# A change to a kernel

A Trainium2 kernel in raw Bass. Each change is traced through the code before it is run; then its result is given, and at the end why.

## The inputs

The reference program's inputs, by name, type and shape:

~~~text
x: float32 [4, 512, 1024]
ctx_4096: float32 [4, 64, 1024]
g_xattn: float32 [1]
g_ffn: float32 [1]
L0_xattn_Wq: float32 [1024, 4096]
L0_xattn_bq: float32 [4096]
L0_xattn_Wkv: float32 [1024, 2048]
L0_xattn_bkv: float32 [2048]
L0_xattn_Wo: float32 [4096, 1024]
L0_xattn_bo: float32 [1024]
L0_ffn_w12: float32 [2048, 1024]
L0_ffn_b12: float32 [2048]
L0_ffn_w3: float32 [1024, 1024]
L0_ffn_b3: float32 [1024]
~~~

## The kernel

This version passes the check below. Parts that the changes do not touch are left out, as marked.

~~~python
from contextlib import ExitStack
import numpy as np
import concourse.bass as bass
from concourse import mybir
F32 = mybir.dt.float32
F32R = mybir.dt.float32r
ALU = mybir.AluOpType
ACT = mybir.ActivationFunctionType
AX = mybir.AxisListType
P = 128
BATCH, SEQ, HID = 4, 512, 1024
KEYS = 64
HEADS, GROUPS, HDIM = 32, 8, 128
GH = HEADS // GROUPS
T = SEQ // P
SG = 4
SH = HEADS // SG
NK = SH * KEYS
KC = NK // P
MC = HID // P
# ... lines 21 to 26 left out
PAIRS = BATCH // 2
HALF = 512
KVJ = 2 * GROUPS
EPS = 1e-5
# ... lines 31 to 46 stand in the diff
    return 2 * b + 2 if b < BATCH - 1 else 2 * BATCH - 1
def key_turns(sg):
    return [("M", sg, h, c) for h in range(SH) for c in range(MC // 2)]
def value_turns(sg):
    return [("V", sg, k, half, u, pair) for k in range(KC) for half in range(2) for u in range(2)
            for pair in range(PAIRS)]
def token_turns(which, b, t):
    return [(which, b, t, half) for half in range(2)]
# ... lines 55 to 58 left out
def with_bias(turns):
    out = []
    for turn in turns:
        if turn[3] == 0 and turn[2] % GH == 0:
            out.append(("C", turn[1] * SH // GH + turn[2] // GH))
        out.append(turn)
    return out
def mixed(some, others):
    out, i = [], 0
    for n, turn in enumerate(some):
        while i * len(some) < n * len(others):
            out.append(others[i])
            i += 1
        out += with_bias([turn])
# ... lines 73 to 79 stand in the diff
            parts[n, part] = mixed(keys[:m], values[:v])
            keys, values = keys[m:], values[v:]
# ... lines 82 to 88 stand in the diff
        return "L2", b - 1, at - 3
    first = n - (SG * T - 2)
    b, t = divmod(first, SG * T)
# ... lines 92 to 94 left out
def bank_turns():
    order, place = [], {}
    def put(turn, on):
        order.append(turn)
        place[turn] = on
# ... lines 100 to 106 stand in the diff
            for tokens in token_turns("L1", 0, turn[2] // 2):
                put(tokens, n % 5)
                n += 1
    for k in range(NS + 2):
        for i, turn in enumerate(WOVEN.get((k, 0), ())):
            put(turn, (3, 4, 0, 1, 2)[i % 5])
# ... lines 113 to 118 left out
        for i, turn in enumerate(WOVEN.get((k, 1), ())):
# ... lines 120 to 125 left out
        for turn in out_turns(p):
            put(turn, (0, 1, 3, 4)[turn[3] % 4])
# ... lines 128 to 147 stand in the diff
        ACT_TURN[_turn] = len(ACT_TURN) + 1
    if by_dve(_turn):
        DVE_TURN[_turn] = len(DVE_TURN) + 1
BEFORE = {}
_on = {}
for _turn in TURNS:
    BEFORE[_turn] = _on.get(BANK[_turn])
    _on[BANK[_turn]] = _turn
def build(nc, x, ctx_t, g_xattn, g_ffn, wq_t, bq, wkv, bkv, wo, bo, w12, b12, w3, b3, ident_in, out):
    with ExitStack() as stack:
        sem = lambda name: stack.enter_context(nc.semaphore(name))
        bank = lambda name: stack.enter_context(nc.psum_tensor(name, [P, HALF], F32))
        KB = 1024
# ... lines 161 to 163 left out
        def at(name, shape, dt, offset):
            size = 4 * int(np.prod(shape[1:]))
            assert offset + size <= SIZE, name
            return nc.alloc_sbuf_tensor_at(name, shape, dt, offset=base + offset)
# ... lines 168 to 173 left out
        m_raw = at("m_raw", [P, SH, MC, KEYS], F32, 96 * KB)
# ... lines 175 to 180 left out
        pt_hi = at("pt_hi", [P, 2, KC, P], F32R, 182 * KB)
        pt_lo = at("pt_lo", [P, 2, KC, P], F32R, 186 * KB)
        sbias = at("sbias", [P, 2, NK], F32, 190 * KB)
# ... lines 184 to 196 stand in the diff
        values_raw = at("values_raw", [P, 2, PAIRS, 3, KEYS], F32, 199 * KB)
        values_lo = at("values_lo", [P, 2, PAIRS, 3, KEYS], F32R, 199 * KB)
        wkv_hi = at("wkv_hi", [P, KV_RING, HID], F32R, 0)
# ... lines 200 to 223 left out
        top = [202 * KB]
# ... lines 225 to 237 left out
        var_eps = small("var_eps", [P, 2, T])
        rstd = small("rstd", [P, 2, T])
# ... lines 240 to 245 stand in the diff
        ps_t = [bank("ps_t0"), bank("ps_t1")]
# ... lines 247 to 253 stand in the diff
        x1_dram = nc.dram_tensor("x1_scratch", (BATCH * SEQ, HID), F32, kind="Internal").ap()
        x2_dram = nc.dram_tensor("x2_scratch", (BATCH, 2, T, P, MC, P), F32, kind="Internal").ap()
# ... lines 256 to 259 left out
        wq_v = wq_t.rearrange("(s h p) n -> s h p n", s=SG, p=P)
# ... lines 261 to 269 left out
        kv_stored = [[sem(f"kv_stored{u}{g}") for g in range(GROUPS)] for u in range(2)]
        keys_in = [sem("keys_in0"), sem("keys_in1")]
        values_in = [sem("values_in0"), sem("values_in1")]
        wq0_in = [sem(f"wq0_in{h}") for h in range(SH)]
        wq_in = [sem(f"wq_in{s}") for s in range(WQ_RING)]
        wo_in = [sem(f"wo_in{s}") for s in range(WO_RING)]
        sb_stored = sem("sb_stored")
        sbias_in = [sem("sbias_in0"), sem("sbias_in1")]
        m0_stored = [sem(f"m0_stored{s}") for s in range(M0_SLOTS)]
        m_stored = [sem(f"m_stored{s}") for s in range(M_SLOTS)]
        v_stored = [sem(f"v_stored{s}") for s in range(V_SLOTS)]
        m_in = sem("m_in")
# ... lines 282 to 295 left out
        act_turn = sem("act_turn")
# ... lines 297 to 324 left out
        m_ready = sem("m_ready")
# ... lines 326 to 333 left out
        bias_added = sem("bias_added")
        b3_added = sem("b3_added")
# ... lines 336 to 342 stand in the diff
        def wait_both(eng, turn):
            if by_dve(turn):
                eng.wait_ge(dve_turn, DVE_TURN[turn])
            if by_act(turn):
                eng.wait_ge(act_turn, ACT_TURN[turn])
        def wait_made(eng, turn):
            eng.wait_ge(w_ready, AT[turn] + 1)
        last_key = lambda sg: key_turns(sg)[-1]
        last_value = lambda sg: value_turns(sg)[-1]
        def wait_all(eng, turns):
            for counted, number, taker in ((act_turn, ACT_TURN, by_act), (dve_turn, DVE_TURN, by_dve)):
                taken = [number[turn] for turn in turns if taker(turn)]
# ... lines 355 to 365 stand in the diff
        def next_values(turn):
            _, sg, k, half, u, pair = turn
            g = value_group(sg, k) + 1
            return g if (k % 2, half, u, pair) == (1, 0, 0, 0) and g < GROUPS else None
        def loads_of(i):
            return 1 + i // SG % 2
        def key_group(sg, h):
            return sg * SH // GH + h // GH
# ... lines 374 to 377 left out
        def wait_m_stored(eng):
            for s in range(M_SLOTS):
                eng.wait_ge(m_stored[s], 16 * len(range(s, M_STORES, M_SLOTS)))
        def wait_v_stored(eng):
            for s in range(V_SLOTS):
                eng.wait_ge(v_stored[s], 16 * len(range(s, V_STORES, V_SLOTS)))
        def wait_m0_stored(eng):
            for s in range(M0_SLOTS):
                eng.wait_ge(m0_stored[s], 16 * len(range(s, SH, M0_SLOTS)))
# ... lines 387 to 389 left out
        def free_m_stage(eng, n):
            if n >= M_SLOTS:
                eng.wait_ge(m_stored[n % M_SLOTS], 16 * (n // M_SLOTS))
# ... lines 393 to 398 left out
        def _(sp):
# ... lines 400 to 412 left out
            for j in range(KV_RING, KVJ):
                wait_made(sp, ("K", j - KV_RING))
                sp.dma_start(wkv_raw[:, j % KV_RING, :], wkv[j]).then_inc(wkv_in[j % KV_RING], 16)
                n = j - KV_RING
                if n < T:
# ... lines 418 to 431 stand in the diff
                if unit < WO_UNITS:
                    wait_made(sp, turn)
                    load_wo_unit(unit)
            def load_wo_unit(unit):
                pair, u = divmod(unit, 2)
                pair, half = divmod(pair, 2)
                sg, k = divmod(pair, KC)
                sp.dma_start(wo_raw[unit % WO_RING][:, :], wo_v[sg, 2 * k + u, :, half * HALF:(half + 1) * HALF])\
                    .then_inc(wo_in[unit % WO_RING], 16)
            def load_keys(g):
                sp.wait_ge(kv_stored[0][g], 16)
                if g >= 2:
                    sg, h = divmod((g - 1) * GH - 1, SH)
                    wait_made(sp, ("M", sg, h, MC // 2 - 1))
                sp.dma_start(keys_sb[:, g % 2, :], kv_dram[0, g]).then_inc(keys_in[g % 2], 16)
            def load_values(g):
                sp.wait_ge(kv_stored[1][g], 16)
                if g >= 2:
                    sg, h = divmod((g - 1) * GH - 1, SH)
                    wait_made(sp, ("V", sg, h // 2, 1, 1, PAIRS - 1))
                source = kv_dram[1, g].rearrange("p (q u m) -> p q u m", q=PAIRS, u=2)
                sp.dma_start(values_raw[:, g % 2, :, 0:2, :], source).then_inc(values_in[g % 2], 16)
                sp.dma_start(values_raw[:, g % 2, :, 2, :], source[:, :, 0, :]).then_inc(values_in[g % 2], 16)
            def load_score_bias(i):
# ... lines 456 to 463 left out
                else:
                    to = sbias[:, i % 2, :].rearrange("p (k u m) -> p u k m", u=2, m=KEYS)
                    for u in range(2):
                        sp.dma_start(to[:, u], row.rearrange("g (h u) m -> u (g h) m", u=2)[1 - u].unsqueeze(0)
                                     .to_broadcast([P, KC, KEYS])).then_inc(sbias_in[i % 2], 16)
            def spread_bias(g):
                sp.wait_ge(dve_turn, DVE_TURN[("C", g)])
                sg, at_group = divmod(g, 2)
                sp.dma_start(sb_dram[:, sg, at_group].rearrange("b h m -> h b m"),
                             sb_out[0:GH, at_group, :].rearrange("h (b m) -> h b m", b=BATCH)).then_inc(sb_stored, 16)
# ... lines 474 to 484 left out
            for g in range(GROUPS):
                sp.wait_ge(kv_stored[0][g], 16)
# ... lines 487 to 499 stand in the diff
                        if turn[0] == "C":
# ... lines 501 to 511 stand in the diff
                                load_wo(turn)
                                if half == 1 and u == 1 and k % 2 == 1 and value_group(sg, k) + 2 < GROUPS:
# ... lines 514 to 520 left out
            for i in range(SG, NI):
                b, sg = divmod(i, SG)
# ... lines 523 to 533 stand in the diff
                load_score_bias(i)
                if b == 1:
                    sp.dma_start(v_raw[:, :, :], v1_dram[sg].rearrange("k p n -> p k n")).then_inc(v_in, 32)
                else:
                    for low in range(2):
                        rows = slice(low * KEYS, (low + 1) * KEYS)
                        u = low if b == 2 else 1 - low
                        sp.dma_start(v_raw[rows, :, :].rearrange("p k (f n) -> p k f n", f=2),
                                     v23_dram[sg, :, :, u, rows, :].rearrange("k f p n -> p k f n")).then_inc(v_in, 16)
# ... lines 543 to 595 left out
            for n in range(4 * T):
# ... lines 597 to 605 left out
                if n + RES < 4 * T:
                    _, p, half, t = out_turns(0)[n + RES]
                    load_resid(p, half, t)
            for n in range(RES):
                _, p, half, t = out_turns(1)[n]
# ... lines 611 to 614 left out
            for n in range(4 * T):
                if n < FC // 2:
                    load_w3(0, n)
                if n + RES < 4 * T:
                    _, p, half, t = out_turns(1)[n + RES]
                    load_resid(p, half, t)
        @block.gpsimd
        def _(pool):
            for j in range(KVJ):
                u, g = divmod(j, GROUPS)
                pool.wait_ge(act_turn, ACT_TURN[("K", j)])
# ... lines 626 to 633 left out
            def add_bo(b, t):
                pool.wait_ge(norm_ready, norm_turn(ln1(b), t) + 1)
                nc.gpsimd.tensor_tensor(acc[b % 2][:, t, :], acc[b % 2][:, t, :], (bo_first if b == 0 else bo_row)[:, :],
                                        ALU.add)\
                    .then_inc(bias_added, 1)
# ... lines 639 to 644 left out
            def store_x2(b, t):
                pool.wait_ge(dve_turn, DVE_TURN[("L2", b, t, 1)])
# ... lines 647 to 681 stand in the diff
            pool.wait_ge(b3_in, 16)
            nc.gpsimd.tensor_scalar(b3_row[:, :], b3_row[:, :], tanh_g[:, 1:2], None, ALU.mult)\
# ... lines 684 to 693 left out
        def _(pe):
# ... lines 695 to 713 left out
            def score_bias(turn):
# ... lines 715 to 717 left out
                pe.matmul(on(turn)[0:GH, 0:CTX], bq_sb[:, g, :], keys_sb[:, g % 2, :], start=True, stop=True)\
                    .then_inc(w_ready, 1)
# ... lines 720 to 734 stand in the diff
            def value_product(turn):
                _, sg, k, half, u, pair = turn
                unit, g = wo_unit(sg, k, half, u), value_group(sg, k)
                pe.wait_ge(values_ready, g + 1)
                pe.wait_ge(wo_ready, unit + 1)
                free_bank(turn)
                both = slice(u, u + 2)
                three_pass(on(turn)[:, :],
                           values_hi[:, g % 2, pair, both, :].rearrange("p u m -> p (u m)"),
                           values_lo[:, g % 2, pair, both, :].rearrange("p u m -> p (u m)"),
                           wo_hi[unit % WO_RING][:, :], wo_lo[unit % WO_RING][:, :], True, True).then_inc(w_ready, 1)
# ... lines 746 to 752 left out
            def transpose_tokens(which, b, t):
                q = norm_turn(ln1(b) if which == "L1" else ln2(b), t)
                pe.wait_ge(norm_ready, q + 1)
                for turn in token_turns(which, b, t):
                    half = turn[3]
                    free_bank(turn)
                    for c in range(4):
                        mm = pe.transpose(on(turn)[:, c * P:(c + 1) * P],
                                          x_norm[:, q % 2, (4 * half + c) * P:(4 * half + c + 1) * P], ident[:, :])
                    mm.then_inc(w_ready, 1)
# ... lines 763 to 787 left out
            def attend(n):
# ... lines 789 to 791 left out
                for turn in attend_turns(n):
# ... lines 793 to 797 left out
                    for k in range(KC):
                        mm = three_pass(on(turn)[:, :], pt_hi[:, n % 2, k, :], pt_lo[:, n % 2, k, :],
                                        v_hi[:, k, cols], v_lo[:, k, cols], k == 0, k == KC - 1)
                    mm.then_inc(w_ready, 1)
# ... lines 802 to 808 stand in the diff
            for n in range(NS + 2):
                if n < NS:
                    scores(n)
                for turn in WOVEN.get((n, 0), ()):
                    product(turn)
# ... lines 814 to 821 left out
            def hidden(p, f, k, u):
                n = (p * FC + f) * 2 + k
                unit = 2 * f + u
                if k == 0:
                    pe.wait_ge(w12_ready, p * 2 * FC + unit + 1)
# ... lines 827 to 833 left out
                ps = (ps_s, ps_t)[u][k]
# ... lines 835 to 838 left out
            for p in range(PASSES):
# ... lines 840 to 846 left out
                for turn in out_turns(p):
                    _, _, half, t = turn
# ... lines 849 to 859 left out
        def _(act):
# ... lines 861 to 875 left out
            def normalise(event, b, t):
                q = norm_turn(event, t)
                act.wait_ge(ln_step, (event + 1) * LN_STEPS)
                if q == T:
                    wait_m_stored(act)
                    wait_v_stored(act)
                if q >= 2:
                    before, s = divmod(q - 2, T)
                    which = [(("L1", v) if ln1(v) == before else ("L2", v)) for v in range(BATCH)
                             if before in (ln1(v), ln2(v))][0]
                    wait_made(act, (which[0], which[1], s, 1))
                nc.scalar.activation(x_norm[:, q % 2, :], acc[b % 2][:, t, :], ACT.Identity,
                                     bias=shift[:, event % 2, t:t + 1], scale=rstd[:, event % 2, t:t + 1])\
                    .then_inc(norm_ready, 1)
            def tokens_hi(which, b, t):
                for turn in token_turns(which, b, t):
                    half = turn[3]
                    wait_made(act, turn)
                    if which == "L2" and half == 0 and b * T + t >= 1:
                        act.wait_ge(x2_stored, 32 * (b * T + t))
                    if which == "L1":
                        to = x_hi[:, t, 4 * half:4 * half + 4, :]
                    else:
                        to = x2s_hi[:, 4 * half:4 * half + 4, :]
                    nc.scalar.activation(to, on(turn)[:, :].rearrange("p (c n) -> p c n", c=4), ACT.Copy)\
                        .then_inc(act_turn, 1)
            def first_key_product_out(turn):
                _, _, h, c2 = turn
                ps = on(turn)[:, :].rearrange("p (c b m) -> p c b m", c=2, b=BATCH)
# ... lines 905 to 925 stand in the diff
                n = v_store(sg, k, half, u, pair)
                stage = v_stage[n % V_SLOTS]
                wait_made(act, turn)
                if pair == 0:
                    own, other = slice(u * KEYS, (u + 1) * KEYS), slice((1 - u) * KEYS, (2 - u) * KEYS)
# ... lines 931 to 934 left out
                    nc.scalar.activation(stage[other, :], ps[other, :], ACT.Copy).then_inc(act_turn, 1)
                else:
                    free_v_stage(act, n)
                    nc.scalar.activation(stage[:, :], ps[:, :], ACT.Copy).then_inc(act_turn, 1)
            def split_values_hi(g):
                act.wait_ge(values_in[g % 2], 32 * (g // 2 + 1))
                if g >= 2:
                    sg, h = divmod((g - 1) * GH - 1, SH)
                    wait_made(act, ("V", sg, h // 2, 1, 1, PAIRS - 1))
                nc.scalar.activation(values_hi[:, g % 2, :, :, :], values_raw[:, g % 2, :, :, :], ACT.Copy)\
                    .then_inc(values_hi_ready, 1)
            def split_wo_hi(unit):
                act.wait_ge(wo_in[unit % WO_RING], 16 * (unit // WO_RING + 1))
                if unit >= WO_RING:
                    pair, u = divmod(unit - WO_RING, 2)
                    pair, half = divmod(pair, 2)
                    sg, k = divmod(pair, KC)
                    wait_made(act, ("V", sg, k, half, u, PAIRS - 1))
                nc.scalar.activation(wo_hi[unit % WO_RING][:, :], wo_raw[unit % WO_RING][:, :], ACT.Copy)\
# ... lines 954 to 974 stand in the diff
                    act.wait_ge(s_ready, i * T)
                c = slice(2 * piece, 2 * piece + 2)
                nc.scalar.activation(m_hi[:, c, :].rearrange("p c (h m) -> p c h m", h=SH),
                                     m_raw[:, :, c, :].rearrange("p h c m -> p c h m"), ACT.Copy)\
                    .then_inc(m_hi_ready, 1)
            def split_v_hi(i, half, piece):
                if i < SG:
                    wait_all(act, [turn for turn in value_turns(i) if turn[5] == 0])
# ... lines 983 to 989 left out
                nc.scalar.activation(v_hi[:, ks, cols], v_raw[:, ks, cols], ACT.Copy).then_inc(v_hi_ready, 1)
# ... lines 991 to 997 left out
            def split_w12_hi(p, n):
# ... lines 999 to 1003 left out
                nc.scalar.activation(w12_hi[p][s][:, :, :], w12_raw[p][s][:, :, :], ACT.Copy).then_inc(w12_hi_ready, 1)
            split_wkv_hi(0)
            for k in range(2):
                part = slice(k * (MC // 2), (k + 1) * (MC // 2))
                act.wait_ge(ctx_in[k], 16)
                nc.scalar.activation(ctx_hi[:, part, :], ctx_raw[:, part, :], ACT.Copy).then_inc(ctx_hi_ready, 1)
# ... lines 1010 to 1014 left out
            for j in range(KVJ):
# ... lines 1016 to 1019 left out
                    root(0)
# ... lines 1021 to 1040 stand in the diff
                    split_m_hi(i + 1, 0)
                    split_m_hi(i + 1, 1)
# ... lines 1043 to 1049 left out
                    split_m_hi(i + 1, 3)
                if n >= NS:
# ... lines 1052 to 1057 stand in the diff
                        for piece in range(2):
                            split_v_hi(i, half, piece)
                if soon:
                    normalise(ln1(soon[1]) if soon[0] == "L1" else ln2(soon[1]), soon[1], soon[2])
            def split_w3_hi(load, u, piece):
                act.wait_ge(w3_in[piece], 16 * (load + 1))
                fs = slice(2 * piece, 2 * piece + 2)
                nc.scalar.activation(w3_hi[u][:, fs, :], w3_raw[u][:, fs, :], ACT.Copy).then_inc(w3_hi_ready, 1)
# ... lines 1066 to 1112 left out
        def _(dve):
# ... lines 1114 to 1154 left out
            def tokens_lo(which, b, t):
                for turn in token_turns(which, b, t):
                    half = turn[3]
                    dve.wait_ge(act_turn, ACT_TURN[turn])
                    cs = slice(4 * half, 4 * half + 4)
                    if which == "L1":
                        to, hi = x_lo[:, t, cs, :], x_hi[:, t, cs, :]
                    else:
                        to, hi = x2s_lo[:, cs, :], x2s_hi[:, cs, :]
                    nc.vector.tensor_tensor(to, on(turn)[:, :].rearrange("p (c n) -> p c n", c=4), hi.bitcast(F32),
                                            ALU.subtract).then_inc(dve_turn, 1)
            def take_score_bias(turn):
                g = turn[1]
                wait_made(dve, turn)
                if g >= 2:
                    dve.wait_ge(sb_stored, 16 * (g - 1))
                nc.vector.tensor_copy(sb_out[0:GH, g % 2, :], on(turn)[0:GH, 0:CTX]).then_inc(dve_turn, 1)
            def first_key_product_out(turn):
                _, _, h, c2 = turn
                ps = on(turn)[:, :].rearrange("p (c b m) -> p c b m", c=2, b=BATCH)
                hi = m_hi[:, 2 * c2:2 * c2 + 2, h * KEYS:(h + 1) * KEYS]
                dve.wait_ge(act_turn, ACT_TURN[turn])
# ... lines 1177 to 1196 stand in the diff
                ps = on(turn)
                n = v_store(sg, k, half, u, pair)
                stage = v_stage[n % V_SLOTS]
                wait_made(dve, turn)
                if pair == 0:
                    own, other = slice(u * KEYS, (u + 1) * KEYS), slice((1 - u) * KEYS, (2 - u) * KEYS)
# ... lines 1203 to 1206 left out
                    nc.vector.tensor_copy(stage[other, :], ps[other, :]).then_inc(dve_turn, 1)
                else:
                    free_v_stage(dve, n)
                    nc.vector.tensor_copy(stage[:, :], ps[:, :]).then_inc(dve_turn, 1)
            def split_values_lo(g):
                dve.wait_ge(values_hi_ready, g + 1)
                nc.vector.tensor_tensor(values_lo[:, g % 2, :, :, :], values_raw[:, g % 2, :, :, :],
                                        values_hi[:, g % 2, :, :, :].bitcast(F32), ALU.subtract).then_inc(values_ready, 1)
            def split_wo_lo(unit):
                s = unit % WO_RING
                dve.wait_ge(wo_hi_ready, unit + 1)
                nc.vector.tensor_tensor(wo_lo[s][:, :], wo_raw[s][:, :], wo_hi[s][:, :].bitcast(F32), ALU.subtract)\
                    .then_inc(wo_ready, 1)
            def products_out(turns):
# ... lines 1221 to 1236 stand in the diff
                nc.vector.tensor_tensor(m_lo[:, c, :].rearrange("p c (h m) -> p c h m", h=SH),
                                        m_raw[:, :, c, :].rearrange("p h c m -> p c h m"),
                                        m_hi[:, c, :].rearrange("p c (h m) -> p c h m", h=SH).bitcast(F32),
                                        ALU.subtract).then_inc(m_ready, 1)
# ... lines 1241 to 1247 left out
            def softmax_start(n):
                i = n // T
                if n % T == 0:
                    dve.wait_ge(sbias_in[i % 2], 16 * sum(loads_of(m) for m in range(i % 2, i + 1, 2)))
# ... lines 1252 to 1297 left out
            for k in range(2):
                part = slice(k * (MC // 2), (k + 1) * (MC // 2))
# ... lines 1300 to 1304 left out
            for j in range(1, KVJ):
# ... lines 1306 to 1308 left out
                if j == 9 + T:
                    variances(0)
# ... lines 1311 to 1325 stand in the diff
                ahead = t == T - 1 and i + 1 < NI
                if ahead and i + 1 >= SG:
                    split_m_lo(i + 1, 0)
                    split_m_lo(i + 1, 1)
# ... lines 1330 to 1335 stand in the diff
                if ahead and i + 1 < SG:
                    split_m_lo(i + 1, 0)
# ... lines 1338 to 1345 left out
                    split_m_lo(i + 1, 3)
                if n >= NS:
# ... lines 1348 to 1353 stand in the diff
                products_out(WOVEN.get((n, 1), ()))
                if t == 1 and i < NI:
# ... lines 1356 to 1449 left out
~~~

## The check

Each version is built for the chip and then run in the instruction-level simulator with its race detector on. The run must end, and the outputs must be finite and agree with the reference within bounds. A version can fail by a data race, a semaphore race, a deadlock, NaN or inf, wrong values, a read of memory that it has not written, or a refusal by the build. The simulator fills memory that was never written with NaN and refuses most reads of bytes that still belong to an earlier tile.

## Change 1, to the kernel above

~~~diff
--- before.py
+++ after.py
@@ -31,16 +31,17 @@
 SCALE = 1.0 / float(np.sqrt(HDIM))
 KV_RING = 8
 KV_AHEAD = 4
-WQ_RING = 2
-WO_RING = 3
+WQ_RING = 3
+WO_RING = 4
 V_SLOTS = 4
-M_SLOTS = 2
+M_SLOTS = 4
 M0_SLOTS = 5
 W12_RING = 3
 RES = 3
-WEAVE = ((0, 8, 0, 8), (0, 8, 0, 8), (10, 4, 10, 4), (12, 4, 0, 4),
+WEAVE = ((2, 6, 2, 6), (2, 6, 2, 6), (8, 4, 8, 4), (8, 4, 0, 4),
          (5, 4, 5, 4), (5, 4, 5, 4), (4, 4, 4, 4), (4, 4, 0, 4),
          (6, 4, 6, 4), (6, 4, 6, 4), (8, 8, 0, 8), (0, 8, 0, 8))
+FIRST_VALUES = 8
 def ln1(b):
     return 0 if b == 0 else 2 * b - 1
 def ln2(b):
@@ -73,7 +74,7 @@
     return out + others[i:]
 def woven_parts():
     keys = [turn for sg in range(1, SG) for turn in key_turns(sg)]
-    values = [turn for sg in range(SG) for turn in value_turns(sg)]
+    values = [turn for sg in range(SG) for turn in value_turns(sg)][FIRST_VALUES:]
     parts = {}
     for n, (m0, v0, m1, v1) in enumerate(WEAVE):
         for part, (m, v) in enumerate(((m0, v0), (m1, v1))):
@@ -82,7 +83,7 @@
     assert not keys and not values
     return parts
 WOVEN = woven_parts()
-FIRST_KEYS = with_bias(key_turns(0))
+FIRST = with_bias(key_turns(0)[:16]) + mixed(key_turns(0)[16:], value_turns(0)[:FIRST_VALUES])
 def token_step(n):
     b, at = divmod(n, SG * T)
     if 3 <= at < 3 + T and 1 <= b < BATCH:
@@ -100,7 +101,7 @@
     for j in range(KVJ):
         put(("K", j), (0, 1, 3, 4)[j % 4])
     n = 0
-    for turn in FIRST_KEYS:
+    for turn in FIRST:
         put(turn, n % 5)
         n += 1
         if turn[0] == "M" and turn[2] % 2 == 1 and turn[3] == MC // 2 - 1:
@@ -128,20 +129,22 @@
     return order, place
 TURNS, BANK = bank_turns()
 AT = {turn: n for n, turn in enumerate(TURNS)}
-WOVEN_AT = {}
-for _n in range(len(WEAVE)):
-    for _part in range(2):
-        for _turn in WOVEN[_n, _part]:
-            if _turn[0] != "C":
-                WOVEN_AT[_turn] = len(WOVEN_AT)
 def by_act(turn):
-    if turn in WOVEN_AT:
-        return WOVEN_AT[turn] % 2 == 0
-    return turn[0] in ("K", "M", "L1", "L2")
+    if turn[0] == "V":
+        return turn not in BY_DVE
+    return turn[0] in ("K", "L1", "L2") or (turn[0] == "M" and turn[1] == 0)
 def by_dve(turn):
-    if turn in WOVEN_AT:
-        return WOVEN_AT[turn] % 2 == 1
+    if turn[0] == "V":
+        return turn in BY_DVE
     return turn[0] in ("C", "M", "L1", "L2", "A", "F")
+BY_DVE = {turn for part in WOVEN.values() if all(other[0] == "V" for other in part)
+          for turn in part if turn[5] == 1}
+def wo_units(turns):
+    out = []
+    for turn in turns:
+        if turn[0] == "V" and turn[5] == 0:
+            out.append(((turn[1] * KC + turn[2]) * 2 + turn[3]) * 2 + turn[4])
+    return out
 ACT_TURN, DVE_TURN = {}, {}
 for _turn in TURNS:
     if by_act(_turn):
@@ -184,13 +187,13 @@
         bo_row = at("bo_row", [P, HID], F32, 194 * KB)
         b3_row = at("b3_row", [P, HID], F32, 198 * KB)
         wq0_sb = at("wq0_sb", [P, SH, HID], F32, 96 * KB)
-        m0_stage = [at(f"m0_stage{s}", [P, BATCH - 1, MC, KEYS], F32, (32 + 6 * s) * KB) for s in range(M0_SLOTS)]
+        m0_stage = [at(f"m0_stage{s}", [P, MC // 2, BATCH - 1, 2, KEYS], F32, (32 + 6 * s) * KB)
+                    for s in range(M0_SLOTS)]
         bo_first = at("bo_first", [P, HID], F32, 172 * KB)
-        wq_ring = at("wq_ring", [P, WQ_RING, HID], F32, 144 * KB)
-        wo_raw = [at(f"wo_raw{s}", [P, HALF], F32, (152 + 2 * s) * KB) for s in range(WO_RING)]
-        wo_lo = [at(f"wo_lo{s}", [P, HALF], F32R, (152 + 2 * s) * KB) for s in range(WO_RING)]
-        wo_hi = [at(f"wo_hi{s}", [P, HALF], F32R, (158, 166, 180)[s] * KB) for s in range(WO_RING)]
-        m_stage = [at(f"m_stage{s}", [P, BATCH - 1, MC // 2, KEYS], F32, (160 + 3 * s) * KB) for s in range(M_SLOTS)]
+        wq_ring = [at(f"wq_ring{s}", [P, HALF], F32, (144 + 2 * s) * KB) for s in range(WQ_RING)]
+        wo_raw = [at(f"wo_raw{s}", [P, HALF], F32, (150 + 2 * s) * KB) for s in range(WO_RING)]
+        wo_lo = [at(f"wo_lo{s}", [P, HALF], F32R, (150 + 2 * s) * KB) for s in range(WO_RING)]
+        m_stage = [at(f"m_stage{s}", [P, BATCH - 1, 2, KEYS], F32, 160 * KB + 1536 * s) for s in range(M_SLOTS)]
         v_stage = [at(f"v_stage{s}", [P, HALF], F32, (168 + 2 * s) * KB) for s in range(V_SLOTS)]
         values_hi = at("values_hi", [P, 2, PAIRS, 3, KEYS], F32R, 194 * KB)
         keys_sb = at("keys_sb", [P, 2, CTX], F32, 197 * KB)
@@ -240,6 +243,8 @@
         shift = small("shift", [P, 2, T])
         row_max = small("row_max", [P, 2, SH])
         row_sum = small("row_sum", [P, 2, SH])
+        wo_hi = [at(f"wo_hi{s}", [P, HALF], F32R, (158, 166, 180)[s] * KB) for s in range(WO_RING - 1)]
+        wo_hi.append(at("wo_hi3", [P, HALF], F32R, top[0]))
         ps_w = [bank("ps_w0"), bank("ps_w1")]
         ps_o = [bank("ps_o0"), bank("ps_o1")]
         ps_s = [bank("ps_s0"), bank("ps_s1")]
@@ -247,7 +252,7 @@
         wide = ps_w + ps_t[1:] + ps_o
         on = lambda turn: wide[BANK[turn]]
         kv_dram = nc.dram_tensor("kv_scratch", (2, GROUPS, P, CTX), F32, kind="Internal").ap()
-        m_dram = nc.dram_tensor("m_scratch", (BATCH - 1, SG, P, SH, MC, KEYS), F32, kind="Internal").ap()
+        m_dram = nc.dram_tensor("m_scratch", (SG, SH, MC // 2, P, BATCH - 1, 2, KEYS), F32, kind="Internal").ap()
         v1_dram = nc.dram_tensor("v1_scratch", (SG, KC, P, HID), F32, kind="Internal").ap()
         v23_dram = nc.dram_tensor("v23_scratch", (SG, KC, 2, 2, P, HALF), F32, kind="Internal").ap()
         sb_dram = nc.dram_tensor("sb_scratch", (BATCH, SG, 2, GH, KEYS), F32, kind="Internal").ap()
@@ -336,7 +341,7 @@
         block = stack.enter_context(nc.Block())
         MP = MC // 2
         LN_STEPS = 5
-        M_STORES = (SG - 1) * SH * 2
+        M_STORES = (SG - 1) * SH * (MC // 2)
         V_STORES = SG * KC * 2 * 3
         def norm_turn(event, t):
             return event * T + t
@@ -355,11 +360,12 @@
                 if taken:
                     eng.wait_ge(counted, max(taken))
         def m_store(sg, h, c2):
-            return ((sg - 1) * SH + h) * 2 + c2 // 2
+            return ((sg - 1) * SH + h) * (MC // 2) + c2
         def v_store(sg, k, half, u, pair):
             return ((sg * KC + k) * 2 + half) * 3 + pair * (1 + u)
-        def wq_unit(sg, h):
-            return (sg - 1) * SH + h
+        def wq_unit(sg, h, c2):
+            return ((sg - 1) * SH + h) * 2 + c2 // 2
+        WQ_UNITS = (SG - 1) * SH * 2
         def wo_unit(sg, k, half, u):
             return ((sg * KC + k) * 2 + half) * 2 + u
         WO_UNITS = SG * KC * 4
@@ -418,14 +424,18 @@
                     sp.dma_start(acc[0][:, n, :], x_tiles[0, n]).then_inc(x_in[n], 16)
                 else:
                     for h in range(2 * (n - T), 2 * (n - T) + 2):
-                        sp.dma_start(wq0_sb[:, h, :], wq_v[0, h]).then_inc(wq0_in[h], 16)
+                        sp.dma_start(wq0_sb[:, (h + GH) % SH, :], wq_v[0, h]).then_inc(wq0_in[h], 16)
             sp.dma_start(bo_first[:, :], bo).then_inc(bo_in, 16)
-            def load_wq(unit):
-                sg, h = divmod(unit, SH)
-                if unit >= WQ_RING:
-                    before, m = divmod(unit - WQ_RING, SH)
-                    wait_made(sp, ("M", before + 1, m, MC // 2 - 1))
-                sp.dma_start(wq_ring[:, unit % WQ_RING, :], wq_v[sg + 1, h]).then_inc(wq_in[unit % WQ_RING], 16)
+            def load_wq(turn):
+                unit = wq_unit(*turn[1:]) + WQ_RING
+                if unit < WQ_UNITS:
+                    wait_made(sp, turn)
+                    load_wq_unit(unit)
+            def load_wq_unit(unit):
+                head, j = divmod(unit, 2)
+                sg, h = divmod(head, SH)
+                sp.dma_start(wq_ring[unit % WQ_RING][:, :], wq_v[sg + 1, h, :, j * HALF:(j + 1) * HALF])\
+                    .then_inc(wq_in[unit % WQ_RING], 16)
             def load_wo(turn):
                 _, sg, k, half, u, _ = turn
                 unit = wo_unit(sg, k, half, u) + WO_RING
@@ -487,13 +497,16 @@
                 sp.wait_ge(kv_stored[1][g], 16)
             for unit in range(WO_RING):
                 load_wo_unit(unit)
-            for turn in FIRST_KEYS:
+            for unit in range(WQ_RING):
+                load_wq_unit(unit)
+            for turn in FIRST:
                 if turn[0] == "C":
                     spread_bias(turn[1])
-                elif turn[2] % GH == GH - 1 and turn[3] == MC // 2 - 1:
-                    load_keys(key_group(0, turn[2]) + 2)
-            for unit in range(WQ_RING):
-                load_wq(unit)
+                elif turn[0] == "M":
+                    if turn[2] % GH == GH - 1 and turn[3] == MC // 2 - 1:
+                        load_keys(key_group(0, turn[2]) + 2)
+                elif turn[5] == PAIRS - 1:
+                    load_wo(turn)
             for n in range(len(WEAVE)):
                 for part in range(2):
                     for turn in WOVEN[n, part]:
@@ -501,11 +514,10 @@
                             spread_bias(turn[1])
                         elif turn[0] == "M":
                             _, sg, h, c2 = turn
-                            if c2 == MC // 2 - 1:
-                                if wq_unit(sg, h) + WQ_RING < (SG - 1) * SH:
-                                    load_wq(wq_unit(sg, h) + WQ_RING)
-                                if h % GH == GH - 1 and key_group(sg, h) + 2 < GROUPS:
-                                    load_keys(key_group(sg, h) + 2)
+                            if c2 % 2 == 1:
+                                load_wq(turn)
+                            if c2 == MC // 2 - 1 and h % GH == GH - 1 and key_group(sg, h) + 2 < GROUPS:
+                                load_keys(key_group(sg, h) + 2)
                         else:
                             _, sg, k, half, u, pair = turn
                             if pair == PAIRS - 1:
@@ -523,11 +535,14 @@
                 sp.wait_ge(m_ready, (i - 1) * MP)
                 if i == SG:
                     wait_m0_stored(sp)
+                source = m_dram[sg, :, :, :, b - 1].rearrange("h k p c m -> p h k (c m)")
+                to = m_raw[:, :, :, :].rearrange("p h (k c) m -> p h k (c m)", c=2)
                 if b % 2 == 0:
-                    sp.dma_start(m_raw[:, :, :, :], m_dram[b - 1, sg]).then_inc(m_in, 16)
+                    sp.dma_start(to, source).then_inc(m_in, 128)
                 else:
                     for u in range(2):
-                        sp.dma_start(m_raw[:, u::2, :, :], m_dram[b - 1, sg][:, 1 - u::2, :, :]).then_inc(m_in, 16)
+                        for k in range(MC // 2):
+                            sp.dma_start(to[:, u::2, k, :], source[:, 1 - u::2, k, :]).then_inc(m_in, 16)
                 sp.wait_ge(v_ready, i * 4)
                 if i == SG:
                     wait_v_stored(sp)
@@ -647,35 +662,43 @@
                 pool.dma_start(x2_dram[b, 0, t], x2s_hi[:, :, :].bitcast(F32)).then_inc(x2_stored, 16)
                 pool.dma_start(x2_dram[b, 1, t], x2s_lo[:, :, :].bitcast(F32)).then_inc(x2_stored, 16)
             scale_bo(1)
-            for h in range(SH):
-                if h % 2 == 1:
-                    add_bo(0, h // 2)
-                wait_both(pool, ("M", 0, h, MC // 2 - 1))
-                pool.dma_start(m_dram[:, 0, :, h].rearrange("b p c m -> p b (c m)"),
-                               m0_stage[h % M0_SLOTS][:, :, :, :].rearrange("p b c m -> p b (c m)"))\
-                    .then_inc(m0_stored[h % M0_SLOTS], 16)
+            def store_values(turn):
+                _, sg, k, half, u, pair = turn
+                s = v_store(sg, k, half, u, pair) % V_SLOTS
+                if pair == 1:
+                    wait_both(pool, turn)
+                    pool.dma_start(v23_dram[sg, k, half, u], v_stage[s][:, :]).then_inc(v_stored[s], 16)
+                elif u == 1:
+                    wait_both(pool, ("V", sg, k, half, 0, 0))
+                    wait_both(pool, turn)
+                    pool.dma_start(v1_dram[sg, k, :, half * HALF:(half + 1) * HALF], v_stage[s][:, :])\
+                        .then_inc(v_stored[s], 16)
+            for t in range(2):
+                add_bo(0, t)
+            for turn in FIRST:
+                if turn[0] == "V":
+                    store_values(turn)
+                elif turn[0] == "M" and turn[3] == MC // 2 - 1:
+                    h = turn[2]
+                    wait_both(pool, turn)
+                    pool.dma_start(m_dram[0, h].rearrange("k p b c m -> p k (b c m)"),
+                                   m0_stage[h % M0_SLOTS][:, :, :, :, :].rearrange("p k b c m -> p k (b c m)"))\
+                        .then_inc(m0_stored[h % M0_SLOTS], 16)
+                    if h == 3:
+                        for t in range(2, T):
+                            add_bo(0, t)
             for n in range(len(WEAVE)):
                 for part in range(2):
                     for turn in WOVEN[n, part]:
-                        if turn[0] == "M" and turn[3] % 2 == 1:
+                        if turn[0] == "M":
                             _, sg, h, c2 = turn
                             s = m_store(sg, h, c2) % M_SLOTS
-                            wait_both(pool, ("M", sg, h, c2 - 1))
                             wait_both(pool, turn)
-                            pool.dma_start(m_dram[:, sg, :, h, 2 * c2 - 2:2 * c2 + 2].rearrange("b p c m -> p b (c m)"),
-                                           m_stage[s][:, :, :, :].rearrange("p b c m -> p b (c m)"))\
+                            pool.dma_start(m_dram[sg, h, c2].rearrange("p b c m -> p (b c m)"),
+                                           m_stage[s][:, :, :, :].rearrange("p b c m -> p (b c m)"))\
                                 .then_inc(m_stored[s], 16)
-                        if turn[0] == "V":
-                            _, sg, k, half, u, pair = turn
-                            s = v_store(sg, k, half, u, pair) % V_SLOTS
-                            if pair == 1:
-                                wait_both(pool, turn)
-                                pool.dma_start(v23_dram[sg, k, half, u], v_stage[s][:, :]).then_inc(v_stored[s], 16)
-                            elif u == 1:
-                                wait_both(pool, ("V", sg, k, half, 0, 0))
-                                wait_both(pool, turn)
-                                pool.dma_start(v1_dram[sg, k, :, half * HALF:(half + 1) * HALF], v_stage[s][:, :])\
-                                    .then_inc(v_stored[s], 16)
+                        elif turn[0] == "V":
+                            store_values(turn)
             scale_bo(2)
             for t in range(T):
                 add_bo(1, t)
@@ -720,15 +743,15 @@
             def key_product(turn):
                 _, sg, h, c2 = turn
                 if sg == 0:
-                    weights, loaded, times = wq0_sb[:, h, :], wq0_in[h], 1
+                    weights, first = wq0_sb[:, (h + GH) % SH, :], 2 * c2
+                    pe.wait_ge(wq0_in[h], 16)
                 else:
-                    unit = wq_unit(sg, h)
-                    weights, loaded, times = wq_ring[:, unit % WQ_RING, :], wq_in[unit % WQ_RING], unit // WQ_RING + 1
-                if c2 == 0:
-                    pe.wait_ge(loaded, 16 * times)
+                    unit = wq_unit(sg, h, c2)
+                    weights, first = wq_ring[unit % WQ_RING], 2 * (c2 % 2)
+                    pe.wait_ge(wq_in[unit % WQ_RING], 16 * (unit // WQ_RING + 1))
                 free_bank(turn)
                 for c in range(2):
-                    n = 2 * c2 + c
+                    n = first + c
                     mm = pe.matmul(on(turn)[:, c * CTX:(c + 1) * CTX], weights[:, n * P:(n + 1) * P],
                                    keys_sb[:, key_group(sg, h) % 2, :], start=True, stop=True)
                 mm.then_inc(w_ready, 1)
@@ -802,7 +825,7 @@
             for j in range(KVJ):
                 key_value(j)
             pe.wait_ge(consts_in, 64)
-            for turn in FIRST_KEYS:
+            for turn in FIRST:
                 product(turn)
                 if turn[0] == "M" and turn[2] % 2 == 1 and turn[3] == MC // 2 - 1:
                     transpose_tokens("L1", 0, turn[2] // 2)
@@ -905,21 +928,10 @@
                 wait_made(act, turn)
                 if c2 % 2 == 0:
                     free_m0_stage(act, h)
-                    nc.scalar.activation(m0_stage[h % M0_SLOTS][:, :, 2 * c2:2 * c2 + 2, :].rearrange("p b c m -> p c b m"),
+                    nc.scalar.activation(m0_stage[h % M0_SLOTS][:, c2, :, :, :].rearrange("p b c m -> p c b m"),
                                          ps[:, :, 1:BATCH, :], ACT.Copy)
                 nc.scalar.activation(m_hi[:, 2 * c2:2 * c2 + 2, h * KEYS:(h + 1) * KEYS], ps[:, :, 0, :], ACT.Copy)\
                     .then_inc(act_turn, 1)
-            def key_product_out(turn):
-                _, sg, h, c2 = turn
-                n = m_store(sg, h, c2)
-                c = 2 * (c2 % 2)
-                ps = on(turn)[:, :].rearrange("p (c b m) -> p c b m", c=2, b=BATCH)
-                wait_made(act, turn)
-                act.wait_ge(m_ready, (sg - 1) * MP)
-                nc.scalar.activation(m_raw[:, h, 2 * c2:2 * c2 + 2, :], ps[:, :, 0, :], ACT.Copy)
-                free_m_stage(act, n)
-                nc.scalar.activation(m_stage[n % M_SLOTS][:, :, c:c + 2, :].rearrange("p b c m -> p c b m"),
-                                     ps[:, :, 1:BATCH, :], ACT.Copy).then_inc(act_turn, 1)
             def value_product_out(turn):
                 _, sg, k, half, u, pair = turn
                 ps = on(turn)
@@ -954,21 +966,16 @@
                     .then_inc(wo_hi_ready, 1)
             def products_out(turns):
                 for turn in turns:
-                    if turn[0] == "M" and by_act(turn):
-                        key_product_out(turn)
-                    elif turn[0] == "V":
+                    if turn[0] == "V":
                         if by_act(turn):
                             value_product_out(turn)
-                        _, sg, k, half, u, pair = turn
                         if next_values(turn):
                             split_values_hi(next_values(turn))
-                        if pair == 0 and wo_unit(sg, k, half, u) + 1 < WO_UNITS:
-                            split_wo_hi(wo_unit(sg, k, half, u) + 1)
             def split_m_hi(i, piece):
                 if i < SG:
                     wait_all(act, key_turns(i))
                 else:
-                    act.wait_ge(m_in, 16 * sum(loads_of(n) for n in range(SG, i + 1)))
+                    act.wait_ge(m_in, 128 * (i - SG + 1))
                 if piece < MP - 1:
                     act.wait_ge(m_used, (i - 1) * (MP - 1) + piece + 1)
                 else:
@@ -1021,20 +1028,26 @@
                 if j == 13:
                     normalise(0, 0, 0)
                     normalise(0, 0, 1)
-            for turn in key_turns(0):
-                first_key_product_out(turn)
-                if turn[2] % 2 == 1 and turn[3] == MC // 2 - 1:
-                    t = turn[2] // 2
-                    tokens_hi("L1", 0, t)
-                    if t + 2 < T:
-                        normalise(0, 0, t + 2)
             split_values_hi(0)
-            split_wo_hi(0)
+            for unit in wo_units(FIRST):
+                split_wo_hi(unit)
+            for turn in FIRST:
+                if turn[0] == "M":
+                    first_key_product_out(turn)
+                    if turn[2] % 2 == 1 and turn[3] == MC // 2 - 1:
+                        t = turn[2] // 2
+                        tokens_hi("L1", 0, t)
+                        if t + 2 < T:
+                            normalise(0, 0, t + 2)
+                else:
+                    products_out([turn])
             for n in range(NS + 2):
                 i, t = divmod(n, T)
                 soon = token_step(n + 1)
                 if soon and soon[2] == 0:
                     root(ln1(soon[1]) if soon[0] == "L1" else ln2(soon[1]))
+                for unit in wo_units(WOVEN.get((n, 0), ())):
+                    split_wo_hi(unit)
                 products_out(WOVEN.get((n, 0), ()))
                 ahead = t == T - 1 and i + 1 < NI
                 if ahead:
@@ -1052,6 +1065,8 @@
                     split_w12_hi(0, n - NS)
                 if token_step(n):
                     tokens_hi(*token_step(n))
+                for unit in wo_units(WOVEN.get((n, 1), ())):
+                    split_wo_hi(unit)
                 products_out(WOVEN.get((n, 1), ()))
                 if t == 1 and i < NI:
                     for half in range(2):
@@ -1177,20 +1192,19 @@
                 if c2 % 2 == 1:
                     free_m0_stage(dve, h)
                     nc.vector.tensor_copy(
-                        m0_stage[h % M0_SLOTS][:, :, 2 * c2:2 * c2 + 2, :].rearrange("p b c m -> p c b m"),
+                        m0_stage[h % M0_SLOTS][:, c2, :, :, :].rearrange("p b c m -> p c b m"),
                         ps[:, :, 1:BATCH, :])
                 nc.vector.tensor_tensor(m_lo[:, 2 * c2:2 * c2 + 2, h * KEYS:(h + 1) * KEYS], ps[:, :, 0, :],
                                         hi.bitcast(F32), ALU.subtract).then_inc(dve_turn, 1)
             def key_product_out(turn):
                 _, sg, h, c2 = turn
                 n = m_store(sg, h, c2)
-                c = 2 * (c2 % 2)
                 ps = on(turn)[:, :].rearrange("p (c b m) -> p c b m", c=2, b=BATCH)
                 wait_made(dve, turn)
                 dve.wait_ge(m_ready, (sg - 1) * MP)
                 nc.vector.tensor_copy(m_raw[:, h, 2 * c2:2 * c2 + 2, :], ps[:, :, 0, :])
                 free_m_stage(dve, n)
-                nc.vector.tensor_copy(m_stage[n % M_SLOTS][:, :, c:c + 2, :].rearrange("p b c m -> p c b m"),
+                nc.vector.tensor_copy(m_stage[n % M_SLOTS][:, :, :, :].rearrange("p b c m -> p c b m"),
                                       ps[:, :, 1:BATCH, :]).then_inc(dve_turn, 1)
             def value_product_out(turn):
                 _, sg, k, half, u, pair = turn
@@ -1221,16 +1235,13 @@
                 for turn in turns:
                     if turn[0] == "C":
                         take_score_bias(turn)
-                    elif turn[0] == "M" and by_dve(turn):
+                    elif turn[0] == "M":
                         key_product_out(turn)
                     elif turn[0] == "V":
                         if by_dve(turn):
                             value_product_out(turn)
-                        _, sg, k, half, u, pair = turn
                         if next_values(turn):
                             split_values_lo(next_values(turn))
-                        if pair == 0 and wo_unit(sg, k, half, u) + 1 < WO_UNITS:
-                            split_wo_lo(wo_unit(sg, k, half, u) + 1)
             def split_m_lo(i, piece):
                 dve.wait_ge(m_hi_ready, (i - 1) * MP + piece + 1)
                 c = slice(2 * piece, 2 * piece + 2)
@@ -1311,15 +1322,16 @@
                 if j == 10 + T:
                     inverse_roots(0)
             dve.wait_ge(tanh_ready, 1)
-            for turn in FIRST_KEYS:
-                if turn[0] == "C":
-                    take_score_bias(turn)
-                else:
+            split_values_lo(0)
+            for unit in wo_units(FIRST):
+                split_wo_lo(unit)
+            for turn in FIRST:
+                if turn[0] == "M":
                     first_key_product_out(turn)
                     if turn[2] % 2 == 1 and turn[3] == MC // 2 - 1:
                         tokens_lo("L1", 0, turn[2] // 2)
-            split_values_lo(0)
-            split_wo_lo(0)
+                else:
+                    products_out([turn])
             for n in range(NS + 2):
                 b, at_step = divmod(n, SG * T)
                 i, t = divmod(n, T)
@@ -1330,6 +1342,8 @@
                 soon = token_step(n + 1)
                 if soon and soon[2] == 0:
                     inverse_roots(ln1(soon[1]) if soon[0] == "L1" else ln2(soon[1]))
+                for unit in wo_units(WOVEN.get((n, 0), ())):
+                    split_wo_lo(unit)
                 if n < NS:
                     softmax_start(n)
                 products_out(WOVEN.get((n, 0), ()))
@@ -1348,6 +1362,8 @@
                     split_w12_lo(0, n - NS)
                 if token_step(n):
                     tokens_lo(*token_step(n))
+                for unit in wo_units(WOVEN.get((n, 1), ())):
+                    split_wo_lo(unit)
                 if n >= 2:
                     accumulate(n - 2, 0)
                     accumulate(n - 2, 1)
~~~

### Trace

1. The diff in order.
 - Constants: WQ_RING 3, WO_RING 4, M_SLOTS 4, a new WEAVE, FIRST_VALUES = 8.
 - Eight value turns move into FIRST, among the last 16 sg-0 key turns.
 - `by_act`/`by_dve` are redrawn; `wo_units` is new.
 - SBUF: m0_stage reshaped, wq_ring split into half rows, wo_raw/wo_lo moved to 150 KB, m_stage 1.5 KB slots, wo_hi3 at `top[0]`.
 - m_dram is reshaped; M_STORES, `m_store` and `wq_unit` renumbered.
 - SP: wq0 slots rotated, wq and wo loaded earlier, m_raw loaded through `to`/`source`.
 - Pool: `store_values` and `add_bo` reordered.
 - PE: weights per half head.
 - ACT/DVE: woven M leaves only through DVE; wo splits run ahead of each part.

2. WEAVE totals. Key counts: 4+4+16+8+10+10+8+4+12+12+8+0 = 96 = 3·8·4. Value counts: 12+12+8·8+16+16 = 120, with 8 in FIRST making 128. sg 0 values end at n=1 (8+12+12 = 32), sg 1 at n=5; sg 1 keys end at (3,0) with 2+2+2+2+8+8+8 = 32. The assertion holds, and each sg ends before its `split_v_hi` or `split_m_hi`.

3. wo ring. Could a split at the head of a part wait for a product in that same part? The largest part has 8 value turns, hence 4 units, and unit n waits for unit n-4, always in an earlier part. SP issues `load_wo` at the earlier turn. FIRST takes units 0..3, loaded without a wait. No cycle follows.

4. wq ring. `load_wq(turn)` runs at c2 = 1 and 3, after `wait_made(sp, turn)`, for unit+3. PE waits for `16 * (unit // WQ_RING + 1)`: unit 0 for 16, unit 3 for 32, unit 47 for 256. `first = 2 * (c2 % 2)` gives columns 0..511 of a half row. The indices agree.

5. m_stage. A slot is 3·2·64·4 = 1536 bytes; four slots fill 160 to 166 KB. Store n waits for 16·(n//4) on its slot; stores number 96, matched by `m_store` up to 95. Woven m_raw writes are all on DVE, and `wait_all(act, key_turns(i))` covers them through dve_turn. For i ≥ SG, `m_in` grows by 128 either in one DMA or through eight of 16, matching `128 * (i - SG + 1)`.

6. wq0 rotation. Heads 4..7 lie at 96 to 112 KB, heads 0..3 at 112 to 128 KB. m_raw at 96 KB is written only after sg-1 products, which follow FIRST in PE order. Heads 0..3 are read before the first V turn. The lines placing v_raw are left out.

7. bo_first is 172 to 176 KB, under v_stage 2 and 3. Pool runs `add_bo(0, 2)` and `add_bo(0, 3)` at h == 3, before any value store. Whether `free_v_stage` waits on `bias_added` is in lines left out. If it does, the last normalise precedes the V turns on ACT, so there is no cycle.

8. Where is x_norm? Its declaration is left out, but `normalise` writes only x_norm, and at q == T it calls `wait_m_stored(act)` and `wait_v_stored(act)`. x_norm is [P, 2, 1024] F32, 8 KB per partition. Those waits would fit an x_norm that shares bytes with the M and V stages, 160 to 166 KB and 168 to 176 KB, but do not show it. A block touching both crosses 166 to 168 KB, which is wo_hi1. It also cannot include bo_first, live at the same time, which puts its end at or below 172 KB; 164 to 172 KB fits.

9. Was that sharing safe before? The old ACT order finished every L1 turn of batch 0 before `split_wo_hi(0)`. Old value products followed the four L1 transposes on PE, so `wait_made` on a V or woven M turn ordered stage writes after those reads. The new order removes that separation.

10. First trip now: ACT runs `normalise(0, 0, 0)` and `normalise(0, 0, 1)` at j == 13, then `split_wo_hi` for units 0..3. Unit 1 writes 166 to 168 KB with only `wo_in` to wait for. PE transposes L1 t=0 only after h=1, and t=1 after h=3. Those products need banks drained by ACT after the splits, so this overwrite is ordered but corrupts a normalised row. `normalise(0, 0, 2)` or `normalise(0, 0, 3)` then overwrites wo_hi1 before unit 1 is used.

11. The last trip. `mixed` places others when i·16 < n·8, so the tail of FIRST is M12, V6, M13, M14, V7, M15, then L1 t=3 halves 0 and 1. V7 is (k 0, half 1, u 1, pair 1): `v_store` = 3+2 = 5, slot 1, bytes 170 to 172 KB, written by ACT after V7 is made and its slot freed. PE reads x_norm slot 1 (q = 3) for L1 t=3.

12. Does a bank wait close that pair? With five banks, L1 half 0 reuses the bank of V6 and half 1 that of M13. Neither waits for V7's output. `norm_ready` came earlier, after h=3. ACT's V7 write waits for V7, not for the later L1 turns. On the 164 KB placement, the write at 170 to 172 KB and the PE read of 168 to 172 KB are unordered. The Trainium skill states that engines run in parallel and synchronise only through semaphores.

13. If x_norm begins at 160 KB, V7 misses it, but step 10's overwrite of wo_hi1 and x_norm remains and gives finite wrong numbers. Space for wo_hi3 at `top[0]` cannot be summed, since the small tensors are left out.

14. Weighing: ring counts, stages and weave close. The exposed sharing is likely x_norm with wo_hi1 and the V stages, now live together in FIRST. The unordered V7 stage write against the L1 t=3 transpose should be reported before outputs are compared; plain wrong values are the nearest alternative. The forecast is a data race, resting on the inferred x_norm placement.

Verdict before the run: it fails with a data race (chance of passing: 17 in 100).

### Result

The version read memory that it had not written, or went out of bounds.

~~~text
RuntimeError: Attempt to read data for sbuf tensor wo_hi1_155 (id: 113) accessed memory that's potentially conflicting with
  - x_norm_59 (line 170, 
~~~

## Trying a fix

Step 10 found this: the cut message has wo_hi1_155 (id 113) conflict with x_norm_59 (line 170). Step 12's stage clash, if it is there, would be the same slip. Buffers live in FIRST can leave 160 to 172 KB; the woven-only wq ring can go there once L1 t=3 is transposed.

~~~diff
--- before.py
+++ after.py
@@ -191,9 +191,9 @@
                     for s in range(M0_SLOTS)]
         bo_first = at("bo_first", [P, HID], F32, 172 * KB)
-        wq_ring = [at(f"wq_ring{s}", [P, HALF], F32, (144 + 2 * s) * KB) for s in range(WQ_RING)]
+        wq_ring = [at(f"wq_ring{s}", [P, HALF], F32, (166 + 2 * s) * KB) for s in range(WQ_RING)]
         wo_raw = [at(f"wo_raw{s}", [P, HALF], F32, (150 + 2 * s) * KB) for s in range(WO_RING)]
         wo_lo = [at(f"wo_lo{s}", [P, HALF], F32R, (150 + 2 * s) * KB) for s in range(WO_RING)]
         m_stage = [at(f"m_stage{s}", [P, BATCH - 1, 2, KEYS], F32, 160 * KB + 1536 * s) for s in range(M_SLOTS)]
-        v_stage = [at(f"v_stage{s}", [P, HALF], F32, (168 + 2 * s) * KB) for s in range(V_SLOTS)]
+        v_stage = [at(f"v_stage{s}", [P, HALF], F32, (144, 146, 172, 174)[s] * KB) for s in range(V_SLOTS)]
         values_hi = at("values_hi", [P, 2, PAIRS, 3, KEYS], F32R, 194 * KB)
         keys_sb = at("keys_sb", [P, 2, CTX], F32, 197 * KB)
@@ -244,5 +244,5 @@
         row_max = small("row_max", [P, 2, SH])
         row_sum = small("row_sum", [P, 2, SH])
-        wo_hi = [at(f"wo_hi{s}", [P, HALF], F32R, (158, 166, 180)[s] * KB) for s in range(WO_RING - 1)]
+        wo_hi = [at(f"wo_hi{s}", [P, HALF], F32R, (158, 148, 180)[s] * KB) for s in range(WO_RING - 1)]
         wo_hi.append(at("wo_hi3", [P, HALF], F32R, top[0]))
         ps_w = [bank("ps_w0"), bank("ps_w1")]
@@ -498,6 +498,4 @@
             for unit in range(WO_RING):
                 load_wo_unit(unit)
-            for unit in range(WQ_RING):
-                load_wq_unit(unit)
             for turn in FIRST:
                 if turn[0] == "C":
@@ -508,4 +506,7 @@
                 elif turn[5] == PAIRS - 1:
                     load_wo(turn)
+            wait_made(sp, ("L1", 0, T - 1, 1))
+            for unit in range(WQ_RING):
+                load_wq_unit(unit)
             for n in range(len(WEAVE)):
                 for part in range(2):
~~~

The wo_hi slots and v_stage now avoid 160 to 172 KB. The 6 KB wq ring fits 166 to 172 KB, loads after the last batch-0 L1 transpose, and is read before the stores that q == T awaits. PE needs no wq unit for that transpose, so no cycle follows. The risks are unprinted tenants of 144 to 150 KB, the room at top[0] and a hidden second fault; a pass is still somewhat likelier. Chance of passing: 66 in 100.

The patched version failed with a data race.

~~~text
RaceCondition: Single-core race (core 0)
WRITE(acc1_58) without proper synchronization with prior op READ(v_stage1_91) that updates v_stored1 to 368, but this WRITE only waited on v_stored1 >= 352. Both are SDMA packets (numbered per (queue, engine) ring, over the whole run, in the order their producers registered them): prior is packets on SWDGE queue 0 (qPoolDynamic) engines 0,1,2,3,4,5,6,7,8,9,10,11,12,13,14,15 (#209 on engine 0); current is packets on HWDGE queue of SP (qSPDynamicHW) engines 0,1,2,3,4,5,6,7,8,9,10,11,12,13,14,15 (#183 on engine 0): different DMA queues, and nothing but a waited semaphore orders packets across que [cut]
[cut]
~~~

### A second try, on top of the first

The first fault no longer shows; the first patch fell short on reuse of its new slots. v_stage1_91 now lies at 146 KB, within acc1_58, which an SP load refills later. That load, likely in the left-out lines after SP's weave loop, has seen v_stored1 only at 352. The first read is the Pool store that brings it to 368, store 89, with store 93 still to reach 384. SP and Pool use different DMA queues, so only a waited semaphore orders them, and making a product says nothing of its stage being stored. The message is cut after that. A repair has to hold SP until every V stage, slot 0 at 144 KB included, is stored. The last woven value turn is the last printed place before those lines, and wait_v_stored waits for 384 on each slot.

~~~diff
--- before.py
+++ after.py
@@ -524,4 +524,6 @@
                             if pair == PAIRS - 1:
                                 load_wo(turn)
+                                if turn == last_value(SG - 1):
+                                    wait_v_stored(sp)
                                 if half == 1 and u == 1 and k % 2 == 1 and value_group(sg, k) + 2 < GROUPS:
                                     load_values(value_group(sg, k) + 2)
~~~

The 96 value stores give 24 per slot, so each wait asks for 384 and covers stores 89 and 93. They also follow PE's last reads of wo_hi1 and the wq ring. All wo units are issued by then, and no V turn needs a later SP load, so no cycle is expected. The risks are a left-out acc1 load placed before this wait, and another unprinted tenant of the moved bytes; a pass is more likely. Chance of passing: 77 in 100.

The patched version passed the check.

The run confirms the two patches together; the patched version was not run on a chip. No run tested a hunk of the first patch alone: the need to move `v_stage`, and x_norm's exact place, rest on left-out lines. The patch cures the overlap. It gives up loading the wq ring before FIRST, and `wait_v_stored(sp)` adds order: it waits for all four slots, although only slots 0 and 1 were moved to 144 to 148 KB. The second try's "every V stage" was therefore wider than the fault. The message names slot 1 alone; that acc1 also covers slot 0, and where its load stands, rest on left-out lines.

## Why change 1 failed

The rule is in the check: most reads of bytes that still belong to an earlier tile are refused. Before the change ACT and DVE reached `split_wo_hi(0)` and `split_wo_lo(0)` after their loops over the sg-0 key turns, so the L1 transposes of batch 0 had finished with x_norm before any wo_hi slot was written. The change puts the splits of units 0 to 3 before those loops, while x_norm is still in use.

The message does not name the reader. DVE's `split_wo_lo(1)` comes earliest, before its FIRST loop; PE's value product comes later. By the code's order DVE's read comes before `normalise(0, 0, 2)`, so PE's value product was the one refused; by which x_norm write rests on left-out lines.

The second fault came with the first patch, which moved stages under acc1. Its rule is that a refill must be ordered after the DMA that reads the old bytes, and from another DMA queue only a waited semaphore gives this. The Trainium skill's DMA page gives the completion semaphore as the ordering that an author has.

A chip would be harmed (not run): by the code's order a normalised row becomes weight data and then weights become a row. The Trainium skill's PSUM page gives strict FIFO queues for ScalarE and VectorE, so the values would simply be wrong.

The trace in hindsight. Step 10 reached the cause; step 14 went wrong. It put the possible V7 race above an overwrite certain on every schedule, and step 13 said that the overwrite "gives finite wrong numbers" and step 14 called it "plain wrong values". The check's own sentence made it a refused read.

Step 10 also says wo_hi1 is overwritten "before unit 1 is used". That holds for PE's product. DVE's `split_wo_lo(1)` reads it earlier: DVE runs it before the FIRST loop, and nine turns on five banks precede L1 t=0, so PE needs DVE's drains before that transpose and `normalise(0, 0, 2)`.

The counts in steps 2, 5 and 11 recount correctly. Step 12's V7 race rests on an assumed 164 KB placement, and no run reported it. The patched version moves the V stages out of both candidate places for x_norm, so its pass does not settle that placement.

To carry over. When a write into a shared buffer is moved ahead of a loop, list every write and read of the tile under the same bytes that is still to come in that loop. Rank first an overwrite that is certain by the code's order and hits bytes still to be read: under this check, most such reads are refused. When a repair moves a buffer, list the later tenants of its new bytes too, and what their first write waits for.
